# A change to a kernel

A Trainium2 kernel in raw Bass. Each change is traced through the code before it is run; then its result is given, and at the end why.

## The inputs

From the reference program:

~~~python
kernel_name = 'mk_gnn_ffn_d1_gnn_r8_b538a9'
_drawn_inputs = setup_inputs
def setup_inputs(seed: int=0):
    np.random.seed(seed)
    _w = jnp.asarray
    def _rec_inputs():
        import jax
        import jax.numpy as jnp
        _gk = jax.random.key(seed)
        x = -6.415e-05 + 1 * jax.random.normal(jax.random.fold_in(_gk, 1), (2500, 512), jnp.float32)
        src = jax.random.randint(jax.random.fold_in(_gk, 2), (80000,), 0, 2500, jnp.int32)
        dst = jax.random.randint(jax.random.fold_in(_gk, 3), (80000,), 0, 2500, jnp.int32)
        _o = jnp.argsort(dst, stable=True)
        src = src[_o]
        dst = dst[_o]
        return (x, src, dst)
    x, src, dst = _rec_inputs()
    def _L0_gnn_setup():
        import jax, jax.numpy as jnp
        import numpy as np
        N_NODES = 2500
        key = jax.random.key(seed)
        ks = jax.random.split(key, 6)
        d = 512
        E = 80000
        x = jax.random.normal(ks[0], (N_NODES, d), dtype=jnp.float32)
        edge_index = jax.random.randint(ks[1], (2, E), 0, N_NODES, dtype=jnp.int64)
        s = 1.0 / np.sqrt(d)
        W1 = jax.random.uniform(ks[2], (d, d), jnp.float32, -s, s)
        b1 = jax.random.uniform(ks[3], (d,), jnp.float32, -s, s)
        W2 = jax.random.uniform(ks[4], (d, d), jnp.float32, -s, s)
        b2 = jax.random.uniform(ks[5], (d,), jnp.float32, -s, s)
        return {'x': x, 'edge_index': edge_index, 'W1': W1, 'b1': b1, 'W2': W2, 'b2': b2}
    _L0_gnn_all = _L0_gnn_setup()
    _L0_gnn_in = {k: v for k, v in _L0_gnn_all.items() if k in ('W1', 'b1', 'W2', 'b2')}
    del _L0_gnn_all
    def _L0_ffn_setup():
        import jax, jax.numpy as jnp
        import numpy as np
        B, L, D, H, E, K = (8, 1024, 512, 256, 8, 2)
        SCALE = 0.02
        key = jax.random.key(seed)
        ks = jax.random.split(key, 6)
        return {'x': jax.random.normal(ks[0], (B, L, D), dtype=jnp.float32), 'Wg': jax.random.normal(ks[1], (D, E), dtype=jnp.float32) * SCALE, 'W1': jax.random.normal(ks[2], (E, D, H), dtype=jnp.float32) * SCALE, 'b1': jax.random.normal(ks[3], (E, H), dtype=jnp.float32) * SCALE, 'W2': jax.random.normal(ks[4], (E, H, D), dtype=jnp.float32) * SCALE, 'b2': jax.random.normal(ks[5], (E, D), dtype=jnp.float32) * SCALE}
    _L0_ffn_all = _L0_ffn_setup()
    _L0_ffn_in = {k: v for k, v in _L0_ffn_all.items() if k in ('Wg', 'W1', 'b1', 'W2', 'b2')}
    del _L0_ffn_all
    return {'x': x, 'src': src, 'dst': dst, 'L0_gnn_W1': _L0_gnn_in['W1'], 'L0_gnn_b1': _L0_gnn_in['b1'], 'L0_gnn_W2': _L0_gnn_in['W2'], 'L0_gnn_b2': _L0_gnn_in['b2'], 'L0_ffn_Wg': _L0_ffn_in['Wg'], 'L0_ffn_W1': _L0_ffn_in['W1'], 'L0_ffn_b1': _L0_ffn_in['b1'], 'L0_ffn_W2': _L0_ffn_in['W2'], 'L0_ffn_b2': _L0_ffn_in['b2']}
def setup_inputs(seed=0):
    import zlib
    import numpy as np
    out = dict(_drawn_inputs(seed))
    spreads = {}
    factors = {'L0_gnn_b1': 8.0, 'L0_gnn_b2': 3.601, 'L0_ffn_b1': 36.336, 'L0_ffn_b2': 6.562}
    for name, (base, spread) in spreads.items():
        noise = np.random.default_rng([zlib.crc32(name.encode()), seed]).standard_normal(out[name].shape)
        drawn = base * np.exp(spread * noise) if base else spread * noise
        out[name] = jnp.asarray(drawn.astype(out[name].dtype))
    for name, factor in factors.items():
        out[name] = (out[name] * factor).astype(out[name].dtype)
    return out
~~~

## The kernel

This version passes the check below. Parts that the changes do not touch are left out, as marked.

~~~python
from contextlib import ExitStack
import concourse.bass as bass
from concourse import mybir
F32 = mybir.dt.float32
F32R = mybir.dt.float32r
F16 = mybir.dt.float16
BF16 = mybir.dt.bfloat16
I32 = mybir.dt.int32
U32 = mybir.dt.uint32
ALU = mybir.AluOpType
ACT = mybir.ActivationFunctionType
AX = mybir.AxisListType
N, D, E = 2500, 512, 80000
P = 125
T = N // P
KC = D // 128
CH = 128
NCH = E // CH
CPP = NCH // P
W = 20
NW = N // W
MW = W * T
KS = 7
KP = 8
ROWS = 640
G = 5
GN = N // G
WG = NW // G
PARTS = 5
WP = WG // PARTS
TP = T // PARTS
LOOK = 6
RING = 4
NE, H, HC = 8, 256, 2
FAR = -1.0e6
EPS = 1e-5
ROUND = 12582912.0
def gnn_moe(nc, x, src, dst, gW1, gb1, gW2, gb2, Wg, eW1, eb1, eW2, eb2, out):
    ctx = ExitStack()
    with ctx:
        def sem(name):
            return ctx.enter_context(nc.semaphore(name))
        def allocator(stack):
            return lambda name, shape, dt: stack.enter_context(nc.sbuf_tensor(name, shape, dt))
        edge_rows = nc.dram_tensor("edge_rows", [ROWS, 2 * CH], F32).ap()
        spans_d = nc.dram_tensor("spans_d", [2, NCH], F32).ap()
        x2_d = nc.dram_tensor("x2_d", [N, D], F32).ap()
        xt_d = nc.dram_tensor("xt_d", [N, D], F32).ap()
        keep = allocator(ctx)
        eps_t = keep("eps_t", [128, 1], F32)
        ident = keep("ident", [128, 128], F32)
        iota_e = keep("iota_e", [P, NE], F32)
        graph = ExitStack()
        sb = allocator(graph)
        xn_hi = sb("xn_hi", [P, T, D], F16)
        xn_lo = sb("xn_lo", [P, T, D], F16)
        counts = sb("counts", [128, 2, T, GN], BF16)
        gather = ExitStack()
        slot_rows = allocator(gather)("slot_rows", [NW, KS, 2 * CH], F32)
        gather.close()
        hot_key = sb("hot_key", [128, RING, KS, MW], F16)
        hot_lo = sb("hot_lo", [128, RING, 128, KP], F16)
        W1_hi, W1_lo, W2_hi, W2_lo = (sb(n, [128, KC, D], F32R) for n in ("W1_hi", "W1_lo", "W2_hi", "W2_lo"))
        b1_col = sb("b1_col", [128, KC], F32)
        b2_row = sb("b2_row", [P, D], F32)
        key_w = sb("key_w", [128, KS, NW], F32)
        lo_w = sb("lo_w", [128, NW, KP], F16)
        iota_key = sb("iota_key", [128, MW], F16)
        iota_lo = sb("iota_lo", [128, 128, KP], F16)
        win_base = sb("win_base", [128, NW], F32)
        self_row = sb("self_row", [128, 255], F16)
        self_cols = sb("self_cols", [128, MW], F16)
        early = ExitStack()
        sb = allocator(early)
        x_in = sb("x_in", [P, 4, D], F32)
        xn = sb("xn", [P, 2, D], F32)
# ... lines 77 to 79 left out
        rstd1 = sb("rstd1", [P, T], F32)
        W_raw = sb("W_raw", [128, KC, D], F32)
        dst_i = sb("dst_i", [P, CPP * CH], I32)
        src_i = sb("src_i", [P, CPP * CH], I32)
        edge_a = sb("edge_a", [P, CPP, CH], F32)
        edge_rows_sb = sb("edge_rows_sb", [P, CPP, 2, CH], F32)
        pad_rows = sb("pad_rows", [ROWS - NCH, 2 * CH], F32)
        spans = sb("spans", [P, 2, CPP], F32)
        spans_b = sb("spans_b", [NW, 2, NCH], F32)
        hit = sb("hit", [NW, 2, NCH], F32)
        chunk_up = sb("chunk_up", [NW, NCH], F32)
        chunk_down = sb("chunk_down", [NW, NCH], F32)
        win_lo = sb("win_lo", [NW, 1], F32)
        win_hi = sb("win_hi", [NW, 1], F32)
        first = sb("first", [NW, 2], F32)
        slot_iota = sb("slot_iota", [NW, KS], F32)
        slot_i = sb("slot_i", [NW, KS], I32)
        early.close()
        late = ExitStack()
        sb = allocator(late)
        hT_hi = sb("hT_hi", [128, KC, GN], F32R)
        hT_lo = sb("hT_lo", [128, KC, GN], F32R)
        h1 = sb("h1", [128, 2, GN], F32)
        h1_hi = sb("h1_hi", [128, KC, GN], F32R)
        h1_lo = sb("h1_lo", [128, KC, GN], F32R)
        x_res = sb("x_res", [P, 2, D], F32)
        x2 = sb("x2", [P, 2, D], F32)
        xt = sb("xt", [P, 2, D], F32)
# ... lines 108 to 110 left out
        rstd2 = sb("rstd2", [P, 2], F32)
        late.close()
        graph.close()
        ffn = ExitStack()
        sb = allocator(ffn)
# ... lines 116 to 132 left out
        scoreT = sb("scoreT", [NE, 4, P], F32)
        he = sb("he", [128, HC, GN], F32)
        he_hi = sb("he_hi", [128, HC, GN], F32R)
        he_lo = sb("he_lo", [128, HC, GN], F32R)
        acc = sb("acc", [P, 4, D], F32)
        ffn.close()
        psum = ctx.enter_context(nc.psum_tensor("psum", [128, 8, 512], F32))
        WIN, AGG, SM = 0, 2, 6
        names = ("dst_in src_in x_in_a x_in_b x_in_c x_in_d w1_in w2_in small_in tables spans_out spans_in rows_out gathered "
                 "stats_ready std_ready xn_ready xn_hi_ready xn_lo_ready x_used "
                 "w_split w_raw_used idx_ready rows_turned rows_used hot_ready win_done counts_ready agg_done "
                 "hT_hi_ready hT_ready mlp1_done relu_ready h1_split mlp2_done x2_ready std2_ready xt_ready "
                 "res_in_a res_in_b res_sum x2_out_a x2_out_b dve_step act_step pool_step "
                 "ew_in_a ew_in_b ew_split xt_in_a xt_in_b turned xT_hi_ready xT_ready gated exp_ready score_ready scoreT_done scoreT_ready "
                 "base_done base_added gate_done spans_ready keys_ready up_done gelu_ready he_split down_done summed x2_in out_done out_done_b").split()
        S = {n: sem(n) for n in names}
        block = ctx.enter_context(nc.Block())
        x_tiles = x.rearrange("(p t) d -> p t d", t=T)
        x_in_sems = [S["x_in_a"], S["x_in_b"], S["x_in_c"], S["x_in_d"]]
        res_in = [S["res_in_a"], S["res_in_b"]]
        x2_out = [S["x2_out_a"], S["x2_out_b"]]
        ew_in = [S["ew_in_a"], S["ew_in_b"]]
        xt_ins = [S["xt_in_a"], S["xt_in_b"]]
        def stepper(eng, s):
            count = [0]
            def step(ins):
                ins.then_inc(s, 1)
                count[0] += 1
                eng.wait_ge(s, count[0])
            return step
        def mlp1_chunks(part):
            return {0: (0, 1), 1: (2, 3)}.get(part, ())
        def mlp2_tiles(part):
            return {3: (0, 1), 4: (2, 3)}.get(part, ())
        @block.sync
        def _(sp):
            sp.dma_start(dst_i[:], dst.rearrange("(p e) -> p e", p=P)).then_inc(S["dst_in"], 16)
            sp.dma_start(src_i[:], src.rearrange("(p e) -> p e", p=P)).then_inc(S["src_in"], 16)
            for t in range(T):
                if t == 4:
                    sp.wait_ge(S["spans_ready"], 1)
                    sp.dma_start(spans_d.rearrange("a (p c) -> p a c", p=P), spans[:]).then_inc(S["spans_out"], 16)
                    sp.wait_ge(S["tables"], 1)
                    sp.dma_start(edge_rows[NCH:ROWS, :], pad_rows[:]).then_inc(S["rows_out"], 16)
                    sp.wait_ge(S["keys_ready"], 1)
                    sp.dma_start(edge_rows[0:NCH, :].rearrange("(p c) e -> p (c e)", p=P),
                                 edge_rows_sb[:].rearrange("p c a e -> p (c a e)")).then_inc(S["rows_out"], 16)
                    sp.wait_ge(S["spans_out"], 16)
                    sp.dma_start(spans_b[:], spans_d.rearrange("(o a) c -> o a c", o=1).broadcast_to([NW, 2, NCH])).then_inc(S["spans_in"], 16)
                if t >= 4:
                    sp.wait_ge(S["xn_ready"], t - 3)
                sp.dma_start(x_in[:, t % 4], x_tiles[:, t]).then_inc(x_in_sems[t % 4], 16)
            for g in range(G):
                for q in range(4):
                    n = 4 * g + q
                    rows = slice(n * P, (n + 1) * P)
                    sp.wait_ge(S["xt_ready"], n + 1)
                    sp.dma_start(x2_d[rows, :], x2[:, q % 2]).then_inc(x2_out[q % 2], 16)
                    sp.dma_start(xt_d[rows, :], xt[:, q % 2]).then_inc(x2_out[q % 2], 16)
            for b in range(2):
                sp.wait_ge(x2_out[b], 32 * 2 * G)
            sp.dma_start(Wg_raw[:], Wg.rearrange("(k p) e -> p k e", p=128)).then_inc(S["small_in"], 16)
            for e in range(2 * NE):
                if e >= 2:
                    sp.wait_ge(S["ew_split"], e - 1)
                v = (eW1[e // 2].rearrange("(k p) h -> p k h", p=128) if e % 2 == 0
                     else eW2[e // 2].rearrange("(k p) h -> p k h", p=128))
                sp.dma_start(e_raw[:, e % 2].rearrange("p (k h) -> p k h", k=v.shape[1]), v).then_inc(ew_in[e % 2], 16)
            for n in range(T):
                g, q = divmod(n, 4)
                if n >= 2:
                    sp.wait_ge(S["turned"], n - 1)
                sp.dma_start(xt_in[:, n % 2], xt_d[n * P:(n + 1) * P, :]).then_inc(xt_ins[n % 2], 16)
                if q == 3:
                    if g >= 1:
                        sp.wait_ge(S["summed"], 4 * NE * g)
                        sp.dma_start(out.rearrange("(g q p) d -> g p q d", g=G, q=4)[g - 1], acc[:]).then_inc(S["out_done"], 16)
                        sp.wait_ge(S["out_done"], 16 * g)
                    sp.dma_start(acc[:], x2_d.rearrange("(g q p) d -> g p q d", g=G, q=4)[g]).then_inc(S["x2_in"], 16)
            sp.wait_ge(S["summed"], 4 * NE * G)
            sp.dma_start(out.rearrange("(g q p) d -> g p q d", g=G, q=4)[G - 1], acc[:]).then_inc(S["out_done"], 16)
            sp.wait_ge(S["out_done"], 16 * G)
        @block.gpsimd
        def _(pool):
            step = stepper(pool, S["pool_step"])
            small = dict(allow_small_or_imprecise_dtypes=True)
            pool.iota(chunk_up[:], pattern=[[1, NCH]], base=1, channel_multiplier=0, **small)
            pool.iota(chunk_down[:], pattern=[[-1, NCH]], base=NCH, channel_multiplier=0, **small)
            pool.iota(win_lo[:], pattern=[[0, 1]], base=0, channel_multiplier=W, **small)
            pool.iota(win_hi[:], pattern=[[0, 1]], base=W - 1, channel_multiplier=W, **small)
            pool.iota(slot_iota[:], pattern=[[1, KS]], base=0, channel_multiplier=0, **small)
            pool.memset(pad_rows[:, 0:CH], FAR)
            pool.memset(pad_rows[:, CH:2 * CH], -1.0).then_inc(S["tables"], 1)
            pool.memset(ident[:], 0.0)
            pool.memset(eps_t[:], EPS)
            pool.iota(iota_e[:], pattern=[[1, NE]], base=0, channel_multiplier=0, **small)
            pool.memset(lo_w[:], -1.0)
            pool.memset(self_row[:], 0.0)
            step(pool.memset(self_cols[:], 0.0))
            pool.affine_select(out=ident[:], in_=ident[:], compare_op=ALU.not_equal, fill=1.0, base=0,
                               pattern=[[-1, 128]], channel_multiplier=1)
            pool.affine_select(out=self_row[:], in_=self_row[:], compare_op=ALU.not_equal, fill=1.0, base=127,
                               pattern=[[-1, 255]], channel_multiplier=1000)
            cols = self_cols[:].rearrange("p (w h) -> p w h", w=W)
            pool.affine_select(out=cols, in_=cols, compare_op=ALU.not_equal, fill=1.0, base=0,
                               pattern=[[1, W], [-1, T]], channel_multiplier=0)
            pool.iota(iota_key[:], pattern=[[1, MW]], base=0, channel_multiplier=0, **small)
            pool.iota(iota_lo[:], pattern=[[1, 128], [0, KP]], base=0, channel_multiplier=0, **small)
            pool.iota(win_base[:], pattern=[[MW, NW]], base=0, channel_multiplier=0, **small).then_inc(S["tables"], 1)
            def low_parts(a, b):
                for t in range(a, b):
                    pool.wait_ge(S["xn_hi_ready"], t + 1)
                    pool.tensor_tensor(xn_lo[:, t], xn[:, t % 2], xn_hi[:, t], ALU.subtract).then_inc(S["xn_lo_ready"], 1)
            low_parts(0, LOOK)
            pool.wait_ge(S["idx_ready"], 1)
            pool.wait_ge(S["rows_out"], 32)
            for k in range(KS):
                pool.indirect_dma_start(out=slot_rows[:, k], out_offset=None, in_=edge_rows[:, :],
                                        in_offset=bass.IndirectOffsetOnAxis(ap=slot_i[:, k:k + 1], axis=0),
                                        bounds_check=ROWS - 1).then_inc(S["gathered"], 16)
            low_parts(LOOK, T)
            for n, (hi, lo, s) in enumerate(((W1_hi, W1_lo, S["w1_in"]), (W2_hi, W2_lo, S["w2_in"]))):
                pool.wait_ge(s, 16)
                step(pool.tensor_copy(hi[:], W_raw[:]))
                pool.tensor_tensor(lo[:], W_raw[:], hi[:].bitcast(F32), ALU.subtract).then_inc(S["w_split"], 1)
            for g in range(G):
                for m in range(KC):
                    pool.wait_ge(S["relu_ready"], 4 * g + m + 1)
                    if m == 0 and g >= 1:
                        pool.wait_ge(S["mlp2_done"], 4 * g)
                    step(pool.tensor_copy(h1_hi[:, m], h1[:, m % 2]))
                    pool.tensor_tensor(h1_lo[:, m], h1[:, m % 2], h1_hi[:, m].bitcast(F32), ALU.subtract)\
                        .then_inc(S["h1_split"], 1)
                for q in range(4):
                    pool.wait_ge(res_in[q % 2], 16 * (2 * g + q // 2 + 1))
                    pool.tensor_tensor(x_res[:, q % 2], x_res[:, q % 2], b2_row[:], ALU.add).then_inc(S["res_sum"], 1)
            for e in range(2 * NE):
                hi, lo = ((eW1_hi, eW1_lo) if e % 2 == 0 else (eW2_hi, eW2_lo))
                pool.wait_ge(ew_in[e % 2], 16 * (e // 2 + 1))
                hv, lv = (v[:, e // 2].rearrange("p k h -> p (k h)") for v in (hi, lo))
                step(pool.tensor_copy(hv, e_raw[:, e % 2]))
                pool.tensor_tensor(lv, e_raw[:, e % 2], hv.bitcast(F32), ALU.subtract).then_inc(S["ew_split"], 1)
        @block.scalar
        def _(act):
            step = stepper(act, S["act_step"])
            for n, (raw, s) in enumerate(((gW1, S["w1_in"]), (gW2, S["w2_in"]))):
# ... lines 279 to 281 left out
                if n == 0:
                    act.dma_start(b1_col[:], gb1.rearrange("(k p) -> p k", p=128), allow_slow_non_contiguous=True).then_inc(S["small_in"], 16)
                    act.dma_start(b2_row[:], gb2.rearrange("(o n) -> o n", o=1).broadcast_to([P, D])).then_inc(S["small_in"], 16)
                    act.wait_ge(S["tables"], 2)
                    for t in range(T):
                        act.wait_ge(S["stats_ready"], t + 1)
                        act.activation(std1[:, t:t + 1], mv1[:, t, 1:2], ACT.Sqrt, bias=eps_t[0:P, 0:1]).then_inc(S["std_ready"], 1)
                        if t >= 1:
                            act.wait_ge(S["xn_ready"], t)
                            act.activation(xn_hi[:, t - 1], xn[:, (t - 1) % 2], ACT.Copy).then_inc(S["xn_hi_ready"], 1)
                    act.wait_ge(S["xn_ready"], T)
                    act.activation(xn_hi[:, T - 1], xn[:, (T - 1) % 2], ACT.Copy).then_inc(S["xn_hi_ready"], 1)
            def load_residual(g, q):
                n = 4 * g + q
                if n >= 2:
                    act.wait_ge(S["x2_ready"], n - 1)
                act.dma_start(x_res[:, q % 2], x[n * P:(n + 1) * P, :]).then_inc(res_in[q % 2], 16)
            def std2s(g, tiles):
                for q in tiles:
                    act.wait_ge(S["x2_ready"], 4 * g + q + 1)
                    act.activation(std2[:, q % 2:q % 2 + 1], mv2[:, q % 2, 1:2], ACT.Sqrt, bias=eps_t[0:P, 0:1])\
                       .then_inc(S["std2_ready"], 1)
                    if q < 2:
                        load_residual(g, q + 2)
            for it in range(G + 3):
                g = it - 2
                for part in range(PARTS):
                    if 0 <= g < G and part == 0:
                        if g == 0:
                            act.wait_ge(S["w_split"], 2)
                        act.wait_ge(S["agg_done"], g + 1)
                        for c in range(KC):
                            if c == 0 and g >= 1:
                                act.wait_ge(S["mlp1_done"], 4 * g)
                            act.activation(hT_hi[:, c], psum[:, AGG + c, 0:GN], ACT.Copy).then_inc(S["hT_hi_ready"], 1)
                    if part == 0 and 0 <= g - 1 < G:
                        std2s(g - 1, (2, 3))
                    if part == 4 and 0 <= g < G:
                        std2s(g, (0, 1))
                    for j in range(WP):
                        if it < G:
                            w = WG * it + WP * part + j
                            act.wait_ge(S["win_done"], w + 1)
                            if part == 0 and j == 0 and it >= 2:
                                act.wait_ge(S["agg_done"], it - 1)
                            place = W * (WP * part + j)
                            act.activation(counts[:, it % 2, :, place:place + W],
                                           psum[:, WIN + j % 2, 0:MW].rearrange("p (w h) -> p h w", w=W),
                                           ACT.Copy).then_inc(S["counts_ready"], 1)
                    if 0 <= g < G:
                        for m in mlp1_chunks(part):
# ... lines 333 to 340 left out
            for g in range(G):
# ... lines 342 to 352 left out
                if g == 0:
                    act.dma_start(eb1_col[:], eb1.rearrange("e (k p) -> p e k", p=128), allow_slow_non_contiguous=True).then_inc(S["small_in"], 16)
                    act.dma_start(eb2_sb[:], eb2[:, :]).then_inc(S["small_in"], 16)
                    act.wait_ge(S["small_in"], 80)
# ... lines 357 to 368 left out
        def _(dve):
# ... lines 370 to 374 left out
            dve.tensor_reduce(spans[:, 0], dst_v, AX.X, ALU.min)
            dve.tensor_reduce(spans[:, 1], dst_v, AX.X, ALU.max).then_inc(S["spans_ready"], 1)
            dve.wait_ge(S["src_in"], 16)
            step(dve.tensor_scalar(lo_part, src_v, 1.0 / T, 0.5 / T - 0.5, ALU.mult, ALU.add))
            step(dve.tensor_scalar(lo_part, lo_part, ROUND, ROUND, ALU.add, ALU.subtract))
            step(dve.scalar_tensor_tensor(edge_a[:], lo_part, -float(T), src_v, ALU.mult, ALU.add))
            dve.scalar_tensor_tensor(key_part, dst_v, float(T), edge_a[:], ALU.mult, ALU.add).then_inc(S["keys_ready"], 1)
            def normalise(t):
                dve.wait_ge(x_in_sems[t % 4], 16 * (t // 4 + 1))
                step(dve.bn_stats(stat1[:, t], x_in[:, t % 4]))
                dve.bn_aggr(mv1[:, t], stat1[:, t]).then_inc(S["stats_ready"], 1)
            def normalise_end(t):
                dve.wait_ge(S["std_ready"], t + 1)
                step(dve.reciprocal(rstd1[:, t:t + 1], std1[:, t:t + 1]))
                if t >= 2:
                    dve.wait_ge(S["xn_lo_ready"], t - 1)
                ins = dve.tensor_scalar(xn[:, t % 2], x_in[:, t % 4], mv1[:, t, 0:1], rstd1[:, t:t + 1],
                                        ALU.subtract, ALU.mult)
                ins.then_inc(S["xn_ready"], 1)
            def find_windows():
                dve.wait_ge(S["tables"], 1)
                dve.wait_ge(S["spans_in"], 16)
                step(dve.tensor_scalar(hit[:, 0], spans_b[:, 0], win_hi[:], None, ALU.is_le))
                step(dve.scalar_tensor_tensor(hit[:, 0], spans_b[:, 1], win_lo[:], hit[:, 0], ALU.is_ge, ALU.mult))
                step(dve.tensor_tensor(hit[:, 1], hit[:, 0], chunk_down[:], ALU.mult))
                step(dve.tensor_reduce(first[:, 0:1], hit[:, 1], AX.X, ALU.max))
                step(dve.tensor_scalar(first[:, 1:2], first[:, 0:1], -1.0, float(NCH), ALU.mult, ALU.add))
                dve.tensor_scalar(slot_i[:], slot_iota[:], first[:, 1:2], None, ALU.add).then_inc(S["idx_ready"], 1)
            def take_rows(k):
                at = 256 * (k % 2)
                dve.tensor_tensor(key_w[:, k], psum[:, AGG + k // 2, at:at + NW], win_base[:], ALU.subtract)
                dve.tensor_copy(lo_w[:, :, k], psum[:, AGG + k // 2, at + 128:at + 128 + NW]).then_inc(S["rows_used"], 1)
            for t in range(T):
                normalise(t)
                if t >= 1:
                    normalise_end(t - 1)
                if t == LOOK:
                    find_windows()
            normalise_end(T - 1)
            dve.wait_ge(S["tables"], 2)
            dve.wait_ge(S["rows_turned"], KS)
            for k in range(KS):
                take_rows(k)
            dve.wait_ge(S["rows_used"], KS)
            def one_hots(w):
                if w >= RING:
                    dve.wait_ge(S["win_done"], w - RING + 1)
                for k in range(KS):
                    dve.tensor_scalar(hot_key[:, w % RING, k], iota_key[:], key_w[:, k, w:w + 1], None, ALU.is_equal)
                dve.tensor_tensor(hot_lo[:, w % RING], iota_lo[:],
                                  lo_w[:, w].rearrange("p (o k) -> p o k", o=1).broadcast_to([128, 128, KP]),
                                  ALU.is_equal).then_inc(S["hot_ready"], 1)
            def split_sums(g):
                if g == 0:
                    dve.wait_ge(S["w_split"], 2)
                for c in range(KC):
                    dve.wait_ge(S["hT_hi_ready"], 4 * g + c + 1)
                    dve.tensor_tensor(hT_lo[:, c], psum[:, AGG + c, 0:GN], hT_hi[:, c].bitcast(F32), ALU.subtract)\
                       .then_inc(S["hT_ready"], 1)
            def residual(g, q):
                n = 4 * g + q
                dve.wait_ge(S["mlp2_done"], n + 1)
                dve.wait_ge(S["res_sum"], n + 1)
                if n >= 2:
                    dve.wait_ge(x2_out[q % 2], 32 * (2 * g + q // 2))
                step(dve.tensor_tensor(x2[:, q % 2], psum[0:P, SM + q % 2, :], x_res[:, q % 2], ALU.add))
                step(dve.bn_stats(stat2[:, q % 2], x2[:, q % 2]))
                dve.bn_aggr(mv2[:, q % 2], stat2[:, q % 2]).then_inc(S["x2_ready"], 1)
            def residual_end(g, q):
                n = 4 * g + q
                dve.wait_ge(S["std2_ready"], n + 1)
                step(dve.reciprocal(rstd2[:, q % 2:q % 2 + 1], std2[:, q % 2:q % 2 + 1]))
                dve.tensor_scalar(xt[:, q % 2], x2[:, q % 2], mv2[:, q % 2, 0:1], rstd2[:, q % 2:q % 2 + 1],
                                  ALU.subtract, ALU.mult).then_inc(S["xt_ready"], 1)
            for it in range(G + 3):
                g = it - 2
# ... lines 451 to 468 left out
            for g in range(G):
                for q in range(4):
                    n = 4 * g + q
                    dve.wait_ge(S["xT_hi_ready"], n + 1)
                    dve.tensor_tensor(xT_lo[:, :, q * P:(q + 1) * P], psum[:, n % 2, 0:4 * P].rearrange("p (c n) -> p c n", c=KC),
                                      xT_hi[:, :, q * P:(q + 1) * P].bitcast(F32), ALU.subtract).then_inc(S["xT_ready"], 1)
                if g == 0:
                    dve.wait_ge(S["small_in"], 48)
                    step(dve.tensor_copy(Wg_hi[:], Wg_raw[:]))
                    dve.tensor_tensor(Wg_lo[:], Wg_raw[:], Wg_hi[:].bitcast(F32), ALU.subtract).then_inc(S["w_split"], 1)
                dve.wait_ge(S["gate_done"], g + 1)
                lg = psum[0:P, 2, 0:4 * NE].rearrange("p (q e) -> p q e", q=4)
# ... lines 481 to 508 left out
                for q in range(4):
                    dve.wait_ge(S["base_done"], 4 * g + q + 1)
                    dve.tensor_tensor(acc[:, q], psum[0:P, 5 + q % 2, :], acc[:, q], ALU.add).then_inc(S["base_added"], 1)
                dve.wait_ge(S["base_added"], 4 * (g + 1))
                for e in range(NE):
                    for m in range(HC):
# ... lines 515 to 518 left out
                        step(dve.tensor_copy(he_hi[:, m], he[:, m]))
                        dve.tensor_tensor(he_lo[:, m], he[:, m], he_hi[:, m].bitcast(F32), ALU.subtract).then_inc(S["he_split"], 1)
                    for q in range(4):
                        n = 4 * (g * NE + e) + q
                        dve.wait_ge(S["down_done"], n + 1)
                        if e:
                            dve.wait_ge(S["summed"], n - 3)
                        dve.scalar_tensor_tensor(acc[:, q], psum[0:P, 5 + q % 2, :], score[:, q, e:e + 1], acc[:, q],
                                                 ALU.mult, ALU.add).then_inc(S["summed"], 1)
        @block.tensor
        def _(pe):
            mm = pe.matmul
            pe.wait_ge(S["tables"], 2)
            pe.wait_ge(S["gathered"], 16 * KS)
            for k in range(KS):
                at = 256 * (k % 2)
                pe.transpose(psum[:, AGG + k // 2, at:at + NW], slot_rows[:, k, 0:CH], ident[0:NW, 0:NW])
                pe.transpose(psum[:, AGG + k // 2, at + 128:at + 128 + NW], slot_rows[:, k, CH:2 * CH], ident[0:NW, 0:NW])\
                  .then_inc(S["rows_turned"], 1)
            def window(w, j):
                free = {0: w, 1: w - 1}.get(j, w - 1)
                if free > 0:
                    pe.wait_ge(S["counts_ready"], free)
                pe.wait_ge(S["hot_ready"], w + 1)
                bank = psum[:, WIN + j % 2, 0:MW]
                mm(bank, self_row[:, 127 - w:255 - w], self_cols[:], start=True, stop=False)
                for k in range(KS):
                    ins = mm(bank, hot_lo[:, w % RING, :, k], hot_key[:, w % RING, k], start=False, stop=(k == KS - 1))
                ins.then_inc(S["win_done"], 1)
            def sums(g, part):
                if part == 0:
                    pe.wait_ge(S["counts_ready"], WG * (g + 1))
                    if g >= 1:
                        pe.wait_ge(S["hT_ready"], 4 * g)
                for t in range(TP * part, TP * part + TP):
                    if g == 0:
                        pe.wait_ge(S["xn_hi_ready"], t + 1)
                        pe.wait_ge(S["xn_lo_ready"], t + 1)
                    for n, half in enumerate((xn_hi, xn_lo)):
                        for c in range(KC):
                            ins = mm(psum[:, AGG + c, 0:GN], half[:, t, c * 128:(c + 1) * 128], counts[0:P, g % 2, t],
                                     start=(t == 0 and n == 0), stop=(t == T - 1 and n == 1))
                if part == PARTS - 1:
                    ins.then_inc(S["agg_done"], 1)
            def mlp1(g, m):
                if m == 0:
                    pe.wait_ge(S["hT_ready"], 4 * (g + 1))
                    pe.wait_ge(S["w_split"], 1)
                if m >= 2:
                    pe.wait_ge(S["relu_ready"], 4 * g + m - 1)
                elif g >= 1:
                    pe.wait_ge(S["x2_ready"], 4 * g + m - 1)
                cols = slice(m * 128, (m + 1) * 128)
                trio = [(W1_hi, hT_hi), (W1_lo, hT_hi), (W1_hi, hT_lo)]
                for k in range(KC):
                    for n, (w_, h_) in enumerate(trio):
                        ins = mm(psum[:, SM + m % 2, 0:GN], w_[:, k, cols], h_[:, k], start=(k == 0 and n == 0),
                                 stop=(k == KC - 1 and n == 2))
                ins.then_inc(S["mlp1_done"], 1)
            def mlp2(g, q):
                if q == 0:
                    pe.wait_ge(S["h1_split"], 4 * (g + 1))
# ... lines 581 to 603 left out
            for g in range(G):
# ... lines 605 to 630 left out
                for q in range(4):
# ... lines 632 to 634 left out
                    elif g >= 1:
                        pe.wait_ge(S["summed"], 4 * NE * g)
                    mm(psum[0:P, 5 + q % 2, :], scoreT[:, q], eb2_sb[:], start=True, stop=True).then_inc(S["base_done"], 1)
                for e in range(NE):
                    pe.wait_ge(S["ew_split"], 2 * NE if g else 2 * e + 2)
# ... lines 640 to 664 left out
_INS = ["x", "src", "dst", "L0_gnn_W1", "L0_gnn_b1", "L0_gnn_W2", "L0_gnn_b2",
        "L0_ffn_Wg", "L0_ffn_W1", "L0_ffn_b1", "L0_ffn_W2", "L0_ffn_b2"]
def kernel(**inputs):
# ... lines 668 to 672 left out
    for name in _INS:
        a = _np.ascontiguousarray(inputs[name])
        arrays[f"in_{name}"] = a
        args.append(nc.dram_tensor(f"in_{name}", a.shape, mybir.dt.from_np(a.dtype), kind="ExternalInput").ap())
    args.append(nc.dram_tensor("out_x", (N, D), F32, kind="ExternalOutput").ap())
# ... lines 678 to 681 left out
~~~

## The check

Each version is built for the chip and then run in the instruction-level simulator with its race detector on. The run must end, and the outputs must be finite and agree with the reference within bounds. A version can fail by a data race, a semaphore race, a deadlock, NaN or inf, wrong values, a read of memory that it has not written, or a refusal by the build. The simulator fills memory that was never written with NaN and refuses most reads of bytes that still belong to an earlier tile.

## Change 1, to the kernel above

~~~diff
--- before.py
+++ after.py
@@ -21,6 +21,7 @@
 NW = N // W
 MW = W * T
 KS = 7
+FULL = 255
 KP = 8
 ROWS = 640
 G = 5
@@ -46,17 +47,31 @@
         spans_d = nc.dram_tensor("spans_d", [2, NCH], F32).ap()
         x2_d = nc.dram_tensor("x2_d", [N, D], F32).ap()
         xt_d = nc.dram_tensor("xt_d", [N, D], F32).ap()
+        range_d = nc.dram_tensor("range_d", [1, 2 * NW + 1], I32).ap()
+        counts_d = nc.dram_tensor("counts_d", [2, 128, T, N], BF16).ap()
         keep = allocator(ctx)
         eps_t = keep("eps_t", [128, 1], F32)
         ident = keep("ident", [128, 128], F32)
+        ones = keep("ones", [P, 1], F32)
+        flag_i = keep("flag_i", [1, 1], I32)
+        range_row = keep("range_row", [1, 2 * NW + 1], I32)
         iota_e = keep("iota_e", [P, NE], F32)
         graph = ExitStack()
         sb = allocator(graph)
         xn_hi = sb("xn_hi", [P, T, D], F16)
         xn_lo = sb("xn_lo", [P, T, D], F16)
+        general = ExitStack()
+        gb = allocator(general)
+        key_all = gb("key_all", [128, ROWS], F32)
+        lo_all = gb("lo_all", [128, ROWS], F32)
+        gen_key = gb("gen_key", [128, MW], F16)
+        gen_lo = gb("gen_lo", [128, 128], F16)
+        gen_counts = gb("gen_counts", [128, 2, T, W], BF16)
+        general.close()
         counts = sb("counts", [128, 2, T, GN], BF16)
         gather = ExitStack()
         slot_rows = allocator(gather)("slot_rows", [NW, KS, 2 * CH], F32)
+        dst_next = allocator(gather)("dst_next", [P, 2, CPP * CH], I32)
         gather.close()
         hot_key = sb("hot_key", [128, RING, KS, MW], F16)
         hot_lo = sb("hot_lo", [128, RING, 128, KP], F16)
@@ -92,6 +107,8 @@
         win_lo = sb("win_lo", [NW, 1], F32)
         win_hi = sb("win_hi", [NW, 1], F32)
         first = sb("first", [NW, 2], F32)
+        span_i = sb("span_i", [NW, 2], I32)
+        flaw = sb("flaw", [P, 4], F32)
         slot_iota = sb("slot_iota", [NW, KS], F32)
         slot_i = sb("slot_i", [NW, KS], I32)
         early.close()
@@ -144,6 +161,8 @@
                  "hT_hi_ready hT_ready mlp1_done relu_ready h1_split mlp2_done x2_ready std2_ready xt_ready "
                  "res_in_a res_in_b res_sum x2_out_a x2_out_b dve_step act_step pool_step "
                  "ew_in_a ew_in_b ew_split xt_in_a xt_in_b turned xT_hi_ready xT_ready gated exp_ready score_ready scoreT_done scoreT_ready "
+                 "next_blank next_in flaws_ready flaws_done range_ready range_out range_in gen_turned gen_taken gen_free gen_ready gen_win gen_evac gen_saved "
+                 "gen_cleared gen_half counts_final counts_in agg_main rest_in "
                  "base_done base_added gate_done spans_ready keys_ready up_done gelu_ready he_split down_done summed x2_in out_done out_done_b").split()
         S = {n: sem(n) for n in names}
         block = ctx.enter_context(nc.Block())
@@ -168,6 +187,13 @@
         def _(sp):
             sp.dma_start(dst_i[:], dst.rearrange("(p e) -> p e", p=P)).then_inc(S["dst_in"], 16)
             sp.dma_start(src_i[:], src.rearrange("(p e) -> p e", p=P)).then_inc(S["src_in"], 16)
+            sp.wait_ge(S["next_blank"], 1)
+            row = CPP * CH
+            for n, ahead in enumerate((1, FULL)):
+                sp.dma_start(dst_next[0:P - 1, n], dst[ahead:ahead + (P - 1) * row].rearrange("(p e) -> p e", e=row))\
+                  .then_inc(S["next_in"], 16)
+                sp.dma_start(dst_next[P - 1:P, n, 0:row - ahead], dst[ahead + (P - 1) * row:E].rearrange("(o e) -> o e", o=1))\
+                  .then_inc(S["next_in"], 16)
             for t in range(T):
                 if t == 4:
                     sp.wait_ge(S["spans_ready"], 1)
@@ -182,13 +208,42 @@
                 if t >= 4:
                     sp.wait_ge(S["xn_ready"], t - 3)
                 sp.dma_start(x_in[:, t % 4], x_tiles[:, t]).then_inc(x_in_sems[t % 4], 16)
-            for g in range(G):
-                for q in range(4):
+            sp.wait_ge(S["range_ready"], 2)
+            sp.dma_start(range_d[0, 0:2 * NW].rearrange("(w a) -> w a", a=2), span_i[:]).then_inc(S["range_out"], 16)
+            sp.dma_start(range_d[:, 2 * NW:], flag_i[:]).then_inc(S["range_out"], 16)
+            sp.wait_ge(S["range_out"], 32)
+            sp.dma_start(range_row[:], range_d[:, :]).then_inc(S["range_in"], 16)
+            sp.wait_ge(S["range_in"], 16)
+            flag = sp.value_load(range_row[0:1, 2 * NW:], min_val=0, max_val=1)
+            with sp.If(flag > 0):
+                with sp.Fori(0, NW) as w:
+                    sp.wait_ge(S["gen_evac"], w + 1)
+                    for n in range(2):
+                        sp.dma_start(counts_d[n, :, :, bass.ds(w * W, W)], gen_counts[:, n]).then_inc(S["gen_saved"], 16)
+            def store(g, tiles):
+                for q in tiles:
                     n = 4 * g + q
                     rows = slice(n * P, (n + 1) * P)
                     sp.wait_ge(S["xt_ready"], n + 1)
                     sp.dma_start(x2_d[rows, :], x2[:, q % 2]).then_inc(x2_out[q % 2], 16)
                     sp.dma_start(xt_d[rows, :], xt[:, q % 2]).then_inc(x2_out[q % 2], 16)
+            def group_counts(n, g):
+                return counts[:, g % 2], counts_d[n, :, :, g * GN:(g + 1) * GN]
+            for it in range(G + 3):
+                if 0 <= it - 3:
+                    store(it - 3, (2, 3))
+                if 0 <= it - 2 < G:
+                    store(it - 2, (0, 1))
+                if 0 <= it - 1 < G:
+                    with sp.If(flag > 0):
+                        sp.wait_ge(S["agg_main"], it)
+                        sp.dma_start(*group_counts(1, it - 1)).then_inc(S["rest_in"], 16)
+                if it < G:
+                    sp.wait_ge(S["counts_ready"], WG * (it + 1))
+                    with sp.If(flag > 0):
+                        sp.dma_start(*group_counts(0, it)).then_inc(S["counts_in"], 16)
+                        sp.wait_ge(S["counts_in"], 16 * (it + 1))
+                    sp.sem_inc(S["counts_final"], 1)
             for b in range(2):
                 sp.wait_ge(x2_out[b], 32 * 2 * G)
             sp.dma_start(Wg_raw[:], Wg.rearrange("(k p) e -> p k e", p=128)).then_inc(S["small_in"], 16)
@@ -216,6 +271,9 @@
         def _(pool):
             step = stepper(pool, S["pool_step"])
             small = dict(allow_small_or_imprecise_dtypes=True)
+            pool.memset(dst_next[:, 0], N)
+            pool.memset(dst_next[:, 1], -1).then_inc(S["next_blank"], 1)
+            pool.memset(ones[:], 1.0)
             pool.iota(chunk_up[:], pattern=[[1, NCH]], base=1, channel_multiplier=0, **small)
             pool.iota(chunk_down[:], pattern=[[-1, NCH]], base=NCH, channel_multiplier=0, **small)
             pool.iota(win_lo[:], pattern=[[0, 1]], base=0, channel_multiplier=W, **small)
@@ -400,6 +458,17 @@
                 step(dve.tensor_reduce(first[:, 0:1], hit[:, 1], AX.X, ALU.max))
                 step(dve.tensor_scalar(first[:, 1:2], first[:, 0:1], -1.0, float(NCH), ALU.mult, ALU.add))
                 dve.tensor_scalar(slot_i[:], slot_iota[:], first[:, 1:2], None, ALU.add).then_inc(S["idx_ready"], 1)
+                step(dve.tensor_tensor(hit[:, 1], hit[:, 0], chunk_up[:], ALU.mult))
+                step(dve.tensor_reduce(first[:, 0:1], hit[:, 1], AX.X, ALU.max))
+                step(dve.tensor_copy(span_i[:, 0:1], first[:, 1:2]))
+                step(dve.scalar_tensor_tensor(span_i[:, 1:2], first[:, 1:2], 1.0, first[:, 0:1], ALU.add, ALU.max))
+                step(dve.scalar_tensor_tensor(flaw[:, 0:1], first[:, 1:2], float(KS), first[:, 0:1], ALU.add, ALU.is_lt))
+                dve.wait_ge(S["next_in"], 64)
+                for n, op in enumerate((ALU.is_gt, ALU.is_equal)):
+                    step(dve.tensor_tensor(edge_a[:].rearrange("p c e -> p (c e)"), dst_i[:], dst_next[:, n], op))
+                    step(dve.tensor_reduce(flaw[:, n + 1:n + 2], edge_a[:], AX.XY, ALU.max))
+                step(dve.tensor_reduce(flaw[:, 3:4], flaw[:, 0:3], AX.X, ALU.add))
+                dve.tensor_copy(flaw[:, 0:1], flaw[:, 3:4]).then_inc(S["flaws_ready"], 1)
             def take_rows(k):
                 at = 256 * (k % 2)
                 dve.tensor_tensor(key_w[:, k], psum[:, AGG + k // 2, at:at + NW], win_base[:], ALU.subtract)
@@ -416,6 +485,39 @@
             for k in range(KS):
                 take_rows(k)
             dve.wait_ge(S["rows_used"], KS)
+            dve.wait_ge(S["flaws_done"], 1)
+            dve.tensor_scalar(flag_i[:], psum[0:1, SM, 0:1], 1.0, None, ALU.min).then_inc(S["range_ready"], 2)
+            dve.wait_ge(S["range_in"], 16)
+            flag = dve.value_load(range_row[0:1, 2 * NW:], min_val=0, max_val=1)
+            with dve.If(flag > 0):
+                dve.memset(key_all[:], FAR)
+                dve.memset(lo_all[:], -1.0).then_inc(S["gen_cleared"], 1)
+                dve.wait_ge(S["gen_cleared"], 1)
+                dve.wait_ge(S["gen_turned"], 1)
+                for n, (table, j) in enumerate((table, j) for table in (key_all, lo_all) for j in range(CPP)):
+                    place = table[:, 0:NCH].rearrange("p (c j) -> p j c", j=CPP)[:, j]
+                    dve.tensor_copy(place, psum[:, AGG + n // 4, 128 * (n % 4):128 * (n % 4) + P]).then_inc(S["gen_taken"], 1)
+                dve.wait_ge(S["gen_taken"], 2 * CPP)
+                visit = dve.alloc_register("dve_visit")
+                dve.reg_mov(visit, 0)
+                with dve.Fori(0, NW) as w:
+                    start = dve.value_load(range_row[0:1, bass.ds(w * 2, 1)], min_val=0, max_val=NCH)
+                    end = dve.value_load(range_row[0:1, bass.ds(w * 2 + 1, 1)], min_val=1, max_val=NCH + 1)
+                    with dve.Fori(start, end) as c:
+                        n = dve.snap(visit, min_val=0, max_val=NW * NCH)
+                        dve.wait_ge(S["gen_free"], n + 1)
+                        dve.tensor_scalar(gen_key[:], iota_key[:], win_base[:, bass.ds(w, 1)], key_all[:, bass.ds(c, 1)],
+                                          ALU.add, ALU.is_equal)
+                        dve.tensor_scalar(gen_lo[:], iota_lo[:, :, 0], lo_all[:, bass.ds(c, 1)], None, ALU.is_equal)\
+                           .then_inc(S["gen_ready"], 1)
+                        dve.reg_add(visit, visit, 1)
+                    dve.wait_ge(S["gen_win"], w + 1)
+                    dve.wait_ge(S["gen_saved"], w * 32)
+                    total = psum[:, WIN, 0:MW].rearrange("p (w h) -> p h w", w=W)
+                    dve.tensor_copy(gen_counts[:, 0], total).then_inc(S["gen_half"], 1)
+                    dve.wait_ge(S["gen_half"], w + 1)
+                    dve.tensor_tensor(gen_counts[:, 1], total, gen_counts[:, 0], ALU.subtract).then_inc(S["gen_evac"], 1)
+                dve.wait_ge(S["gen_saved"], 32 * NW)
             def one_hots(w):
                 if w >= RING:
                     dve.wait_ge(S["win_done"], w - RING + 1)
@@ -535,6 +637,31 @@
                 pe.transpose(psum[:, AGG + k // 2, at:at + NW], slot_rows[:, k, 0:CH], ident[0:NW, 0:NW])
                 pe.transpose(psum[:, AGG + k // 2, at + 128:at + 128 + NW], slot_rows[:, k, CH:2 * CH], ident[0:NW, 0:NW])\
                   .then_inc(S["rows_turned"], 1)
+            pe.wait_ge(S["flaws_ready"], 1)
+            mm(psum[0:1, SM, 0:1], flaw[:, 0:1], ones[:], start=True, stop=True).then_inc(S["flaws_done"], 1)
+            pe.wait_ge(S["range_in"], 16)
+            flag = pe.value_load(range_row[0:1, 2 * NW:], min_val=0, max_val=1)
+            with pe.If(flag > 0):
+                pe.wait_ge(S["rows_used"], KS)
+                for n, (v, j) in enumerate((v, j) for v in range(2) for j in range(CPP)):
+                    ins = pe.transpose(psum[:, AGG + n // 4, 128 * (n % 4):128 * (n % 4) + P], edge_rows_sb[:, j, v], ident[0:P, 0:P])
+                ins.then_inc(S["gen_turned"], 1)
+                pe.sem_inc(S["gen_free"], 1)
+                visit = pe.alloc_register("pe_visit")
+                pe.reg_mov(visit, 0)
+                bank = psum[:, WIN, 0:MW]
+                with pe.Fori(0, NW) as w:
+                    start = pe.value_load(range_row[0:1, bass.ds(w * 2, 1)], min_val=0, max_val=NCH)
+                    end = pe.value_load(range_row[0:1, bass.ds(w * 2 + 1, 1)], min_val=1, max_val=NCH + 1)
+                    pe.wait_ge(S["gen_evac"], w)
+                    mm(bank, self_row[:, bass.ds(w * -1 + 127, 128)], self_cols[:], start=True, stop=False)
+                    with pe.Fori(start, end) as c:
+                        n = pe.snap(visit, min_val=0, max_val=NW * NCH)
+                        pe.wait_ge(S["gen_ready"], n + 1)
+                        mm(bank, gen_lo[:], gen_key[:], start=False, stop=False).then_inc(S["gen_free"], 1)
+                        pe.reg_add(visit, visit, 1)
+                    mm(psum[0:127, WIN, 0:MW], self_row[:, 128:255], self_cols[:], start=False, stop=True)\
+                      .then_inc(S["gen_win"], 1)
             def window(w, j):
                 free = {0: w, 1: w - 1}.get(j, w - 1)
                 if free > 0:
@@ -547,7 +674,7 @@
                 ins.then_inc(S["win_done"], 1)
             def sums(g, part):
                 if part == 0:
-                    pe.wait_ge(S["counts_ready"], WG * (g + 1))
+                    pe.wait_ge(S["counts_final"], g + 1)
                     if g >= 1:
                         pe.wait_ge(S["hT_ready"], 4 * g)
                 for t in range(TP * part, TP * part + TP):
@@ -559,7 +686,16 @@
                             ins = mm(psum[:, AGG + c, 0:GN], half[:, t, c * 128:(c + 1) * 128], counts[0:P, g % 2, t],
                                      start=(t == 0 and n == 0), stop=(t == T - 1 and n == 1))
                 if part == PARTS - 1:
-                    ins.then_inc(S["agg_done"], 1)
+                    ins.then_inc(S["agg_main"], 1)
+                    with pe.If(flag > 0):
+                        pe.wait_ge(S["rest_in"], 16 * (g + 1))
+                        for t in range(T):
+                            for half in (xn_hi, xn_lo):
+                                for c in range(KC):
+                                    mm(psum[:, AGG + c, 0:GN], half[:, t, c * 128:(c + 1) * 128], counts[0:P, g % 2, t],
+                                       start=False, stop=(t == T - 1 and half is xn_lo), skip_group_check=True)
+                    mm(psum[0:127, AGG + KC - 1, 0:MW], self_row[:, 128:255], self_cols[:], start=False, stop=True,
+                       skip_group_check=True).then_inc(S["agg_done"], 1)
             def mlp1(g, m):
                 if m == 0:
                     pe.wait_ge(S["hT_ready"], 4 * (g + 1))
~~~

### Trace

1. Diff, in order.
 - Constants: FULL = 255.
 - DRAM: `range_d` [1,251] and `counts_d`. Keep: `ones`, `flag_i`, `range_row`.
 - `general` tensors alias `counts`; `dst_next` joins `slot_rows` under `hot_key`. Early gains `span_i` and `flaw`.
 - Twenty semaphores.
 - SP: four loads of `dst_next`, the range round trip, a flagged loop, stores regrouped per `it`, `counts_final`.
 - Pool: two memsets of `dst_next`, and `ones`.
 - DVE: flaw tests in `find_windows`, `flag_i`, a flagged general path.
 - PE: a flaw matmul into bank SM, a flagged path, `counts_final` in place of `counts_ready`, `agg_main`, a flagged second pass and a closing matmul carrying `agg_done`.

2. Space. Graph tensors per partition: `xn_hi`+`xn_lo` 40960, `counts` 40000, `hot_key` 4·7·400·2 = 22400, `hot_lo` 8192, four weights 32768, `b1_col`+`b2_row` 2064, `key_w` 3500, `lo_w` 2000, and 800+2048+500+510+800: 156542 B. Early is about 50.3 KB, with statistics of normal size assumed for the omitted lines; keep is about 1.6 KB with the new 1012 B. The sum is near 208.5 KB (decimal) against about 208 KiB usable. The growth is about 1036 B, so it fits. `general` needs 2560+2560+800+256+1600 = 7776 B inside 40000; `gather` needs 7168+5120 = 12288 inside 22400. The semaphore total is 93 of 256.

3. Does `dst_next` hold written bytes? Pool's memsets cover both planes [125,640]; the second increments `next_blank`. Each core finishes its share of the first before the second, so the second's completion covers both. SP waits for 1, then loads. For ahead = 1: 124 rows from dst[1:79361], then dst[79361:80000], 639 entries into 0:639. For 255: the last row takes 385 entries. Four loads give 64, the total, and DVE waits for 64. `hot_key` overwrites the region later, from DVE itself, after the stepped reads. Closed, also against the gather: `slot_rows` is read before `rows_turned` reaches 7, which DVE awaits.

4. Flaw arithmetic. `first[:,1]` is NCH minus the largest chunk_down, the first chunk; `first[:,0]` becomes last+1 through `chunk_up`, which is built before the first `tables` increment. The flaw fires if first+7 < last+1. The passing kernel reads exactly 7 slots and agrees with the reference, so no window needs more. `is_gt` with the next edge fires only on unsorted dst, and dst is argsorted. `is_equal` at distance 255 needs 256 edges at one node; the mean is 32. The fillers N and -1 trigger neither. Each dependent DVE instruction is stepped, including both reuses of `edge_a` and `hit[:,1]`. Columns 0, 1 and 2 of `flaw` are all written on 125 partitions (NW = P). `flaw` sums to zero.

5. Flag transport. PE waits `flaws_ready`; `ones` precedes `tables` = 2, already awaited. The matmul has K=125, M=1, N=1 into bank SM, and DVE reads it after `flaws_done`. No other engine uses SM then: `mlp1` needs `hT_ready`, much later. The output `flag_i` is int32 in SBUF, 0. Is `.then_inc(S["range_ready"], 2)` legal? The Trainium skill gives compute increments as 1, in a short list of constraints, but shows no refusal of 2. This stays a small uncertainty; the SP wait for 2 matches arithmetically.

6. SP writes `span_i` and `flag_i` to `range_d`, waits `range_out` 32 (the full total), loads `range_row`, and waits 16. DVE and PE wait 16 before their `value_load`. Late tensors are written only after windows have run, hence after `range_in`. Does this chain lock? SP has issued every x_in load before the wait (t = 19 needs `xn_ready` 16), and the rows went out at t = 4. DVE needs `rows_turned`, from PE after the gathers; Pool needs `idx_ready` and `rows_out` 32. PE then needs `flaws_ready`, set at t = 6. No cycle.

7. Flag 0: the If bodies are skipped on SP, DVE and PE alike. Every wait on gen_*, `counts_in` and `rest_in` is inside them, as are their increments. `counts_d` is then neither written nor read. The bodies still have to build, and register-valued waits, `bass.ds(w * -1 + 127, 128)` and the nested Fori rest on the builder, about which the Trainium skill does not say.

8. SP regrouping, the likeliest deadlock. it=0: wait `counts_ready` 25, `counts_final` 1. it=1: wait 50, `counts_final` 2. it=2: store(0,(0,1)) needs `xt_ready` 2, then wait 75, `counts_final` 3. ACT takes `agg_done` of g at it = g+2, so sums(g) belong to it = g+1; sums(2) at it=3 need 3. Can `xt_ready` 2 come without sums(2)? ACT makes std2 for tiles 0 and 1 at it=2, part 4, before that part's windows, after mlp2 of part 3. DVE's call sites and PE's loop order are left out, so the exact place is unseen; the two-deep x2 buffers fit an end before tiles 2 and 3.

9. it=3: store(0,(2,3)), store(1,(0,1)), wait 100. residual(0,2) waits `x2_out[0]` 32, fed by the store at it=2; residual(1,0) waits 64, fed by store(0,2), which SP issues ahead of the it=3 wait. it=4 waits 125 and gives `counts_final` 5. it=5, 6, 7 only store; it=7 takes (4, tiles 2 and 3), so all twenty tiles go out in n order and `x2_out` ends at 320 each. The printed lines show no cycle.

10. `counts_final`: ACT's writes of counts reach SP through `counts_ready` and PE through SP's increment issued after its wait. The overwrite at it ≥ 2 still waits `agg_done` it-1. Ordered both ways.

11. The closing matmul on bank AGG+3. `self_row` is 1 only at partition 0, column 127; `self_row[:, 128:255]` is all zero. It adds zero to 127 partitions and 400 columns. The Trainium skill's PSUM page says a matmul without first_mm accumulates where the bit is set; the sums set those bits. `skip_group_check=True` covers the already stopped group. Matmuls complete in program order per the tensor-engine page, so `agg_done` still follows all the sums, and ACT reads only afterwards.

12. Weighing: no certain fault. Remaining doubts are builder acceptance of the dynamic path and of the increment of 2, and the unseen DVE order for step 8. The riskiest new access is PE's read of counts through SP, closed by `sp.wait_ge(S["counts_ready"], WG * (it + 1))` before `sp.sem_inc(S["counts_final"], 1)`. The forecast is a pass.

Verdict before the run: it passes the check (chance of passing: 75 in 100).

### Result

The version passed the check.

## Why change 1 passed

A near version deadlocked:

~~~text
DeadlockException: Deadlock detected!
simulate(): machine quiescent with 10 timeline(s) still parked — deadlock:
  Core 0: DVE waits for an instruction of its own.
  The program has branches, so an instruction said to be still to come may never run.
  Core 0: DVE is stuck at I-2502 (BNStats, kernel.py:542): dve_step (Sem143) is 59 and must be >= 60. DVE I-2502 (BNStats, kernel.py:542) would add 1, but DVE is stuck at it; 199 more instructions would add to it.
[cut]
~~~

From that version to this one:

~~~diff
--- before.py
+++ after.py
@@ -163,5 +163,5 @@
                  "ew_in_a ew_in_b ew_split xt_in_a xt_in_b turned xT_hi_ready xT_ready gated exp_ready score_ready scoreT_done scoreT_ready "
                  "next_blank next_in flaws_ready flaws_done range_ready range_out range_in gen_turned gen_taken gen_free gen_ready gen_win gen_evac gen_saved "
-                 "gen_half counts_final counts_in agg_main rest_in "
+                 "gen_cleared gen_half counts_final counts_in agg_main rest_in "
                  "base_done base_added gate_done spans_ready keys_ready up_done gelu_ready he_split down_done summed x2_in out_done out_done_b").split()
         S = {n: sem(n) for n in names}
@@ -492,5 +492,6 @@
             with dve.If(flag > 0):
                 dve.memset(key_all[:], FAR)
-                step(dve.memset(lo_all[:], -1.0))
+                dve.memset(lo_all[:], -1.0).then_inc(S["gen_cleared"], 1)
+                dve.wait_ge(S["gen_cleared"], 1)
                 dve.wait_ge(S["gen_turned"], 1)
                 for n, (table, j) in enumerate((table, j) for table in (key_all, lo_all) for j in range(CPP)):
~~~

The weak point is a wait count fixed while the program is built, next to code that may be skipped at run time. `stepper` does `count[0] += 1` and `eng.wait_ge(s, count[0])` for each traced call, whether or not the hardware executes the instruction. On these inputs the flag is 0, so DVE skips the body of `with dve.If(flag > 0):`.

In the near version that body held `step(dve.memset(lo_all[:], -1.0))`. The skipped memset never added to `dve_step`, yet later steps counted it. The printed DVE steps agree: 3 for the keys, 40 in the normalise loop and 15 in `find_windows` make 58. The skipped step takes the count to 59, and the `x2` add in `residual` makes it 60. At run time the add brings only 59, and the message reads "dve_step (Sem143) is 59 and must be >= 60", stuck at a BNStats, likely `step(dve.bn_stats(stat2[:, q % 2], x2[:, q % 2]))`.

The passing lines `.then_inc(S["gen_cleared"], 1)` and `dve.wait_ge(S["gen_cleared"], 1)` keep both sides inside the branch, on a semaphore used nowhere else. The rule comes from the code and the message.

The trace in hindsight. The forecast was right. Step 7 decided it: waits on gen_* and their increments sit inside the branches. It covers `gen_cleared`, but never asks whether a `step` call in a skipped body would shift the build-time count of `dve_step`, which is the near version's fault.

One sentence of step 2 is false: "The semaphore total is 93 of 256." The names are 72 before plus 20 new, 92.

The result settles the doubts about the builder: the increment of 2 in step 5 and the dynamic loops in step 7 were accepted. The flagged path itself was not run, since the flag is 0. Steps 8 and 9 rested on left-out call sites of DVE and PE, and the pass bears out their absence of a cycle.

To carry over. When code is put under a runtime branch, check every helper that counts increments while the program is built: a counted increment in a skipped body leaves all later waits on that semaphore one too high, so give the branch its own semaphore, as `gen_cleared` here.
